# A change to a kernel

A Trainium2 kernel in raw Bass. Each change is traced through the code before it is run; then its result is given, and at the end why.

## The inputs

From the reference program:

~~~python
kernel_name = 'mk_macaron_d2_jaxref_r8_693ff9'
~~~

The reference program's inputs, by name, type and shape:

~~~text
L0_attn_hidden_states: float32 [4, 1024, 128]
L0_attn_in_proj_w: float32 [512, 128]
L0_attn_out_proj_w: float32 [128, 256]
L0_attn_conv_w_f: float32 [256, 4]
L0_attn_conv_b_f: float32 [256]
L0_attn_x_proj_w_f: float32 [40, 256]
L0_attn_dt_proj_w_f: float32 [256, 8]
L0_attn_dt_proj_b_f: float32 [256]
L0_attn_A_log_f: float32 [256, 16]
L0_attn_D_f: float32 [256]
L0_attn_conv_w_r: float32 [256, 4]
L0_attn_conv_b_r: float32 [256]
L0_attn_x_proj_w_r: float32 [40, 256]
L0_attn_dt_proj_w_r: float32 [256, 8]
L0_attn_dt_proj_b_r: float32 [256]
L0_attn_A_log_r: float32 [256, 16]
L0_attn_D_r: float32 [256]
L0_ffn_Wr1: float32 [128, 32]
L0_ffn_br1: float32 [32]
L0_ffn_Wr2: float32 [32, 8]
L0_ffn_br2: float32 [8]
L0_ffn_Ws1: float32 [128, 512]
L0_ffn_bs1: float32 [512]
L0_ffn_Ws2: float32 [512, 128]
L0_ffn_bs2: float32 [128]
L0_ffn_We1: float32 [8, 128, 512]
L0_ffn_be1: float32 [8, 512]
L0_ffn_We2: float32 [8, 512, 128]
L0_ffn_be2: float32 [8, 128]
L1_attn_w_in: float32 [384, 128]
L1_attn_b_in: float32 [384]
L1_attn_w_out: float32 [128, 128]
L1_attn_b_out: float32 [128]
L1_ffn_w1_w: float32 [512, 128]
L1_ffn_w1_s: float32 [512]
L1_ffn_w2_w: float32 [512, 128]
L1_ffn_w2_s: float32 [512]
L1_ffn_h1_w: float32 [512, 512]
L1_ffn_h1_s: float32 [512]
L1_ffn_h2_w: float32 [512, 512]
L1_ffn_h2_s: float32 [512]
L1_ffn_w3_w: float32 [128, 512]
L1_ffn_w3_s: float32 [128]
~~~

## The kernel

This version passes the check below. Parts that the changes do not touch are left out, as marked.

~~~python
from contextlib import ExitStack
import numpy as np
import concourse.bass as bass
from concourse import mybir
F32 = mybir.dt.float32
F32R = mybir.dt.float32r
ACT = mybir.ActivationFunctionType
ALU = mybir.AluOpType
AX = mybir.AxisListType.X
P = 128
NBATCH, SEQ = 4, 1024
TOKENS = NBATCH * SEQ
TILES = TOKENS // P
BLK = 512
NBLK = TOKENS // BLK
TPB = BLK // P
EPS = 1e-5
def wait(eng, sem, value):
    if not isinstance(value, int) or value > 0:
        eng.wait_ge(sem, value)
class Chain:
    def __init__(self, eng, sem, base=0):
        self.eng, self.sem, self.base, self.n = eng, sem, base, 0
    def step(self, ins):
        self.n += 1
        ins.then_inc(self.sem, 1)
        return ins
    def join(self):
        wait(self.eng, self.sem, self.base + self.n)
# ... lines 30 to 32 left out
    def sb(self, name, shape, dt=F32):
        return self.ctx.enter_context(self.nc.sbuf_tensor(f"{self.tag}_{name}", shape, dt))
    def ps(self, name, shape, dt=F32):
        return self.ctx.enter_context(self.nc.psum_tensor(f"{self.tag}_{name}", shape, dt))
    def sem(self, name):
        s = self.ctx.enter_context(self.nc.semaphore(f"{self.tag}_{name}"))
        self.sems.append(s)
        return s
# ... lines 41 to 49 left out
        last = dve.bn_stats(stats[:, t, :], x_tile(t))
# ... lines 51 to 54 left out
        last = dve.bn_aggr(mv[:, t, :], stats[:, t, :])
    return last
def moe_ffn(nc, tag, x, ident, w):
# ... lines 58 to 61 left out
    with ExitStack() as ctx:
        ph = Phase(nc, ctx, tag)
        sb, sem = ph.sb, ph.sem
# ... lines 65 to 83 left out
        xn = sb("xn", [P, TPB, P])
        xh, xl = sb("xh", [P, 2, BLK], F32R), sb("xl", [P, 2, BLK], F32R)
# ... lines 86 to 97 left out
        mx, sm, rs, top1, cm, top2, dd, tt, t1, wa, wb = map(g1, (
            "mx", "sm", "rs", "top1", "cm", "top2", "dd", "tt", "t1", "wa", "wb"))
# ... lines 100 to 109 left out
        s_pre = sem("pre")
# ... lines 111 to 113 left out
        s_xn = sem("xn")
        s_xT = sem("xT")
        s_xh, s_xl = sem("xh"), sem("xl")
        s_r1p, s_r1 = sem("r1p"), sem("r1")
        s_lg = sem("lg")
        s_gch = sem("gch")
# ... lines 120 to 130 left out
        s_aT, s_x = sem("aT"), sem("x")
        pieces = [(kind, j) for j in range(JOBS) for kind in (0, 1)]
        with nc.Block() as block:
# ... lines 134 to 294 left out
            def _(dve):
# ... lines 296 to 300 left out
                def normalize(b):
                    wait(dve, s_rstd, b + 1)
                    wait(dve, s_xT, b)
                    for t in range(TPB):
                        last = dve.tensor_scalar(xn[:, t, :], x[:, bass.ds((b * TPB + t) * P, P)],
                                                 mv[:, t, 0:1], rstd[:, t:t + 1], ALU.subtract, ALU.mult)
                    last.then_inc(s_xn, 1)
# ... lines 308 to 369 left out
                def update(b):
                    wait(dve, s_aT, b + 1)
                    xb = x[:, bass.ds(b * BLK, BLK)]
                    dve.scalar_tensor_tensor(xb, T[:], 0.5, xb, ALU.mult, ALU.add).then_inc(s_x, 1)
# ... lines 374 to 380 left out
                def total(b, par):
                    wait(dve, s_dn, JOBS * (b + 1))
                    wait(dve, s_acc, 7 * (b + 1))
                    dve.scalar_tensor_tensor(accf[:], Y[:, (par + E) % 2, :], bs2[:], acc[:],
                                             ALU.add, ALU.add).then_inc(s_yc, 1)
# ... lines 386 to 421 left out
                GATE = {(0, 0): (15,), (0, 1): (16,), (0, 2): (17,), (1, 0): (18, 19), (1, 1): (20, 21),
# ... lines 423 to 487 left out
def ternary_ffn(nc, tag, x, ident, w):
    KC = 4
# ... lines 490 to 492 left out
    with ExitStack() as ctx:
        ph = Phase(nc, ctx, tag)
        sb, sem = ph.sb, ph.sem
        NW = 2 + KC + KC + 1
        wh, wl = sb("wh", [P, NW, 512], F32R), sb("wl", [P, NW, 512], F32R)
# ... lines 498 to 503 left out
        xn = sb("xn", [P, TPB, P])
        xh, xl = sb("xh", [P, 2, BLK], F32R), sb("xl", [P, 2, BLK], F32R)
# ... lines 506 to 508 left out
        U = ph.ps("U", [P, 4, BLK])
        Y = ph.ps("Y", [P, 2, BLK])
        T = ph.ps("T", [P, BLK])
# ... lines 512 to 515 left out
        s_gch = sem("gch")
        s_mv, s_ve, s_rstd, s_xn = sem("mv"), sem("ve"), sem("rstd"), sem("xn")
        s_xT, s_xh, s_xl = sem("xT"), sem("xh"), sem("xl")
# ... lines 519 to 523 left out
        s_aT, s_x = sem("aT"), sem("x")
# ... lines 525 to 557 left out
                def passes(out, piece, c, a, rhs_h, rhs_l, start, stop):
                    c = slice(c * P, (c + 1) * P)
                    pe.matmul(out, wh[:, piece, c], rhs_h, start=start, stop=False)
                    pe.matmul(out, wl[:, piece, c], rhs_h, start=False, stop=False)
                    return pe.matmul(out, wh[:, piece, c], rhs_l, start=False, stop=stop)
# ... lines 563 to 722 left out
                def update(i, a):
                    wait(dve, s_aT, 2 * i + a + 1)
                    xb = x[:, bass.ds((2 * i + a) * BLK, BLK)]
                    dve.scalar_tensor_tensor(xb, T[:], 0.5, xb, ALU.mult, ALU.add).then_inc(s_x, 1)
# ... lines 727 to 770 left out
def mamba(nc, tag, x, ident, w):
    NS = 16
    DBC = 2 * 2 * NS
    DBL = DBC + 8
    HALF = 2
    NCH = SEQ // BLK
    TPS = SEQ // P
    PADW = 3
    PAIRS = 2 * NS * NCH
    UNITS = PAIRS * HALF
    PRE = 2 + 8
    with ExitStack() as ctx:
        ph = Phase(nc, ctx, tag)
        sb, sem = ph.sb, ph.sem
# ... lines 785 to 791 left out
        wo = sb("wo", [P, HALF, P])
# ... lines 793 to 797 left out
        xn = sb("xn", [P, TPS, P])
        xh, xl = sb("xh", [P, SEQ], F32R), sb("xl", [P, SEQ], F32R)
# ... lines 800 to 805 left out
        RING = 4
# ... lines 807 to 814 left out
        Y = ph.ps("Y", [P, 4, BLK])
        Bp = ph.ps("Bp", [P, 2, BLK])
        Cp = ph.ps("Cp", [P, BLK])
        O = ph.ps("O", [P, BLK])
        s_ld, s_sel = sem("ld"), sem("sel")
        s_cst, s_aexp, s_pre = sem("cst"), sem("aexp"), sem("pre")
        s_mv, s_ve, s_rstd = sem("mv"), sem("ve"), sem("rstd")
        s_gch = sem("gch")
        s_xn, s_pp = sem("xn"), sem("pp")
        s_xh, s_xl = sem("xh"), sem("xl")
# ... lines 825 to 833 left out
        s_o, s_x = sem("o"), sem("x")
# ... lines 835 to 844 left out
        def chunk(c):
            return slice(c * BLK, (c + 1) * BLK)
        with nc.Block() as block:
# ... lines 848 to 998 left out
            def _(dve):
                dve.wait_ge(s_cst, 3)
                ch = Chain(dve, s_gch)
                for t in range(TILES):
                    last = dve.bn_stats(stats[:, t, :], x[:, t * P:(t + 1) * P])
                ch.step(last)
                ch.join()
                for t in range(TILES):
                    last = dve.bn_aggr(mv[:, t, :], stats[:, t, :])
# ... lines 1008 to 1015 left out
                CONV, SPLIT, SOFT, GATE = 3, 1, 4, 2
                PER = 4 * CONV + 2 * SPLIT + 4 * SOFT + 4 * GATE
                def batch(i):
                    ch = Chain(dve, s_gch, 1 + PER * i)
                    for t in range(TPS):
                        last = dve.tensor_scalar(xn[:, t, :], x[:, bass.ds((i * TPS + t) * P, P)],
# ... lines 1022 to 1028 left out
                    for k in range(4):
# ... lines 1030 to 1032 left out
                        for s in range(4):
                            off = PADW - s if d == 0 else PADW + s
                            src = xpad[:, h, off:off + SEQ]
# ... lines 1036 to 1038 left out
                            else:
                                ins = dve.scalar_tensor_tensor(cv[:, k % 2, :], src, tap, cv[:, k % 2, :],
# ... lines 1041 to 1046 left out
                    for d in range(2):
# ... lines 1048 to 1050 left out
                        dve.tensor_tensor(bcs[32:64, d, :], dbl[32:64, d, :],
                                          bcs[32:64, d, :].bitcast(F32), ALU.subtract).then_inc(s_bcs, 1)
# ... lines 1053 to 1068 left out
                    for g in range(UNITS):
                        d, n, c, h = units[g]
                        G, Q = i * UNITS + g, i * PAIRS + g // 2
                        wait(dve, s_B, Q + 1)
                        dve.tensor_tensor(bx[:, g % RING, :], u[:, d, h, chunk(c)], Bp[:, (g // 2) % 2, :],
                                          ALU.mult).then_inc(s_bx, 1)
# ... lines 1075 to 1091 left out
                    for c in range(NCH):
                        wait(dve, s_o, NCH * i + c + 1)
                        xb = x[:, bass.ds(i * SEQ + c * BLK, BLK)]
                        dve.tensor_tensor(xb, xb, O[:], ALU.add).then_inc(s_x, 1)
                def scan(i, g):
                    d, n, c, h = units[g]
                    G = i * UNITS + g
                    wait(dve, s_dA, G + 1)
                    wait(dve, s_bx, G + 1)
                    wait(dve, s_hc, G - RING + 1)
# ... lines 1102 to 1104 left out
                    else:
                        wait(dve, s_scan, G - 1)
                        prev = (g - 2) % RING
                        init = H[:, prev, BLK - 1:BLK] if d == 0 else H[:, prev, 0:1]
                    if d == 0:
                        dve.tensor_tensor_scan(H[:, s, :], dA[:, s, :], bx[:, s, :], init, ALU.mult, ALU.add)\
                           .then_inc(s_scan, 1)
                    else:
                        dve.tensor_tensor_scan(H[:, s, ::-1], dA[:, s, ::-1], bx[:, s, ::-1], init,
                                               ALU.mult, ALU.add).then_inc(s_scan, 1)
                batch(0)
                with dve.Fori(1, NBATCH) as i:
                    batch(i)
            @block.gpsimd
            def _(pool):
# ... lines 1120 to 1124 left out
                pool.tensor_scalar(veps[:], mv[:, :, 1], EPS, None, ALU.add).then_inc(s_ve, 1)
                pool.wait_ge(s_ve, 1)
                pool.tensor_tensor(rstd[:], veps[:], mhalf[:], ALU.pow).then_inc(s_rstd, 1)
                def batch(i):
                    for g in range(UNITS):
                        G, Q = i * UNITS + g, i * PAIRS + g // 2
                        wait(pool, s_scan, G + 1)
                        wait(pool, s_cb, Q + 1)
                        wait(pool, s_y, G - RING + 1)
                        pool.tensor_tensor(hc[:, g % RING, :], H[:, g % RING, :], cb[:, (g // 2) % RING, :],
                                           ALU.mult).then_inc(s_hc, 1)
                batch(0)
                with pool.Fori(1, NBATCH) as i:
                    batch(i)
        ph.clear()
def attention(nc, tag, x, ident, w):
    GROUPS, GH = 4, 4
    HD = 8
# ... lines 1143 to 1166 stand in the diff
        NW = 2 * GROUPS
        wst = sb("wst", [P, NW, P])
        wh, wl = sb("wh", [P, NW, P], F32R), sb("wl", [P, NW, P], F32R)
        wvs = sb("wvs", [P, GROUPS * GH * VW])
        wvh, wvl = sb("wvh", [P, GROUPS * GH * VW], F32R), sb("wvl", [P, GROUPS * GH * VW], F32R)
        vb = sb("vb", [P, GROUPS * GH * VW])
        bias, scale, low = sb("bias", [P, NW]), sb("scale", [P, NW]), sb("low", [P, NW])
        bsc = sb("bsc", [P, NW])
# ... lines 1175 to 1180 stand in the diff
        veps, rstd = sb("veps", [P, TILES]), sb("rstd", [P, TILES])
# ... lines 1182 to 1188 stand in the diff
        pt = sb("pt", [P, PR, BLK])
        ov = sb("ov", [P, NCH, BLK])
        rs = sb("rs", [P, TPB, GH])
        on = sb("on", [P, TPS, P])
        oT = sb("oT", [P, NCH, BLK])
        att, pos = sb("att", [P, BLK]), sb("pos", [P, BLK])
        W = ph.ps("W", [P, 5, BLK])
        PV = ph.ps("PV", [P, NCH, BLK])
        M = ph.ps("M", [P, BLK])
# ... lines 1198 to 1214 stand in the diff
        def chunk(c):
            return slice(c * BLK, (c + 1) * BLK)
        def tile(t):
# ... lines 1218 to 1225 stand in the diff
                for dst, src in LOADS:
                    sp.dma_start(dst, src).then_inc(s_ld, 16)
            @block.tensor
            def _(pe):
                def passes(out, ah, al, bh, bl):
# ... lines 1231 to 1346 stand in the diff
                    for j in range(GH):
                        u = v * GH + j
                        n = (i * GROUPS + g) * NT * GH + u
                        wait(act, s_T, n + 1)
# ... lines 1351 to 1387 stand in the diff
                ch = Chain(dve, s_gch)
                for t in range(TILES):
                    last = dve.bn_stats(stats[:, t, :], x[:, tile(t)])
                ch.step(last)
                ch.join()
                for t in range(TILES):
                    last = dve.bn_aggr(mv[:, t, :], stats[:, t, :])
                last.then_inc(s_mv, 1)
                dve.tensor_tensor(bsc[:], bias[:], scale[:], ALU.mult)
                dve.tensor_copy(idr[:], ident[:])
                dve.tensor_copy(mneg[:], mask[:]).then_inc(s_pre, 1)
# ... lines 1399 to 1493 stand in the diff
                pool.memset(V[:], 0.0).then_inc(s_cst, 1)
                pool.memset(mt[:], 0.0).then_inc(s_cst, 1)
                pool.memset(zero[:], 0.0).then_inc(s_cst, 1)
                pool.wait_ge(s_cst, 4)
                pool.wait_ge(s_mv, 1)
# ... lines 1499 to 1515 stand in the diff
                def mask_step(i, g, v):
                    wait(pool, s_exp, ((i * GROUPS + g) * NT + v + 1) * GH)
                    pool.tensor_tensor(spare[:, DIAG.index(v) % 4:DIAG.index(v) % 4 + 1], zero[:, 0, 0:1], zero[:, 0, 0:1],
                                       ALU.add)
# ... lines 1520 to 1536 stand in the diff
    with ExitStack() as ctx:
        x = ctx.enter_context(nc.sbuf_tensor("x", [P, (TILES + PAD) * P], F32))
        ident = ctx.enter_context(nc.sbuf_tensor("ident", [P, P], F32))
        s_load = ctx.enter_context(nc.semaphore("load"))
        s_store = ctx.enter_context(nc.semaphore("store"))
        x_tiles = x[:, 0:TOKENS].rearrange("p (t c) -> p t c", t=TILES)
        with nc.Block() as block:
            @block.sync
            def _(sp):
                sp.dma_start(x_tiles, hidden.rearrange("b (t p) c -> p (b t) c", p=P)).then_inc(s_load, 16)
                sp.dma_start(ident[:], identity).then_inc(s_load, 16)
                sp.wait_ge(s_load, 32)
            @block.gpsimd
            def _(pool):
                pool.memset(x[:, TOKENS:], 0.0)
        moe_ffn(nc, "m0", x, ident, moe)
        mamba(nc, "a0", x, ident, mam)
        moe_ffn(nc, "m1", x, ident, moe)
        ternary_ffn(nc, "t0", x, ident, tern)
        attention(nc, "a1", x, ident, att)
        ternary_ffn(nc, "t1", x, ident, tern)
        with nc.Block() as block:
            @block.sync
            def _(sp):
# ... lines 1561 to 1564 left out
def moe_layout(inp):
    g = lambda n: inp["L0_ffn_" + n]
    E, H, HID = g("be2").shape[0], g("Wr1").shape[1], g("Ws1").shape[1]
# ... lines 1568 to 1619 left out
def attention_layout(inp):
    g = lambda n: inp["L1_attn_" + n]
    w_in, b_in = g("w_in"), g("b_in")
    HEADS, HD, GH, ROWS = 16, 8, 4, 32
    GROUPS = HEADS // GH
    wqk = np.zeros((P, 2, GROUPS, GH, ROWS), np.float32)
    bqk, low = np.zeros((2, GROUPS, GH, ROWS), np.float32), np.zeros((2, GROUPS, GH, ROWS), np.float32)
    scale = np.ones((2, GROUPS, GH, ROWS), np.float32)
    for kind in range(2):
# ... lines 1629 to 1636 left out
    scale[0] = np.float32(1.0 / np.sqrt(HD))
# ... lines 1638 to 1640 left out
    cols = lambda a: a.reshape(2 * GROUPS, P).T
# ... lines 1642 to 1655 left out
        return nc.dram_tensor(name, a.shape, mybir.dt.from_np(a.dtype), kind="ExternalInput").ap()
# ... lines 1657 to 1664 left out
~~~

## The check

Each version is built for the chip and then run in the instruction-level simulator with its race detector on. The run must end, and the outputs must be finite and agree with the reference within bounds. A version can fail by a data race, a semaphore race, a deadlock, NaN or inf, wrong values, a read of memory that it has not written, or a refusal by the build. The simulator fills memory that was never written with NaN and refuses most reads of bytes that still belong to an earlier tile.

## Change 1, to the kernel above

~~~diff
--- before.py
+++ after.py
@@ -1143,24 +1143,78 @@
     ROWS = P // GH
     NCH, TPS = SEQ // BLK, SEQ // P
     VW = HD + 1
-    NPP = NCH + 2 * GROUPS * NCH + TPS // 2
+    GV = GH * VW
     PR = 2 * GH
     SU = [(t, c, j) for t in range(TPS) for c in range(t // TPB + 1) for j in range(GH)]
     STEPS = [(c, kt) for c in range(NCH) for kt in range(TPB * (c + 1))]
     NS, NT = len(SU), len(STEPS)
     SPS = NS // NT
     DIAG = [v for v, (c, kt) in enumerate(STEPS) if kt >= TPB * c]
-    def m_uses(g):
+    def slot_uses(stage, g):
+        if stage == "tail":
+            return {3: ("norm", -1, 3, 1), 4: ("oT", -1, 0, 0), 5: ("oT", -1, 0, 1),
+                    6: ("O", -1, 0, 0), 7: ("O", -1, 0, 1)}
         uses = {}
-        if 0 <= g < GROUPS:
-            uses[1], uses[9] = ("max", g, 1), ("norm", g, 0)
-        if 0 <= g - 1 < GROUPS:
-            uses[3] = ("norm", g - 1, 1)
-        if g + 1 < GROUPS:
-            uses[7] = ("max", g + 1, 0)
+        if stage == "pre":
+            uses.update({-7: ("xT", 0, 0, 0), -6: ("xT", 0, 0, 1), -5: ("Q", 0, 0, 0), -4: ("Q", 0, 0, 1),
+                         -3: ("K", 0, 0, 0), -2: ("K", 0, 0, 1), -1: ("V", 0, 0, 0)})
+        else:
+            uses[1], uses[9] = ("max", 0, g, 1), ("norm", 0, g, 0)
+            if g:
+                uses[3] = ("norm", 0, g - 1, 1)
+            elif stage != "first":
+                uses[3] = ("norm", -1, 3, 1)
+        if stage != "last" or g + 2 < GROUPS:
+            rel, n = (g + 2) // GROUPS, (g + 2) % GROUPS
+            uses.update({0: ("Q", rel, n, 0), 2: ("Q", rel, n, 1), 4: ("K", rel, n, 0), 5: ("K", rel, n, 1),
+                         6: ("V", rel, n, 0)})
+        if stage != "last" or g + 1 < GROUPS:
+            uses[7] = ("max", (g + 1) // GROUPS, (g + 1) % GROUPS, 0)
+        if stage in ("mid", "last"):
+            if g == 0:
+                uses[8], uses[10], uses[11] = ("oT", -1, 0, 0), ("oT", -1, 0, 1), ("O", -1, 0, 0)
+            if g == 1:
+                uses[8] = ("O", -1, 0, 1)
+        if stage in ("first", "mid") and g == 1:
+            uses[10], uses[11] = ("xT", 1, 0, 0), ("xT", 1, 0, 1)
         return uses
-    M_ORDER = [u for g in range(-1, GROUPS + 1) for _, u in sorted(m_uses(g).items())]
-    NM = len(M_ORDER)
+    SLOTS = {"pre": [-1], "first": [0, 1, 2, 3], "mid": [0, 1, 2, 3], "last": [0, 1, 2, 3], "tail": [0]}
+    LIST = {st: [(g, v, u) for g in gs for v, u in sorted(slot_uses(st, g).items())]
+            for st, gs in SLOTS.items()}
+    WEIGHT = {"M": lambda k: 1, "D": lambda k: k not in ("Q", "K", "oT"), "A": lambda k: k in ("Q", "K", "oT"),
+              "C": lambda k: {"norm": 1, "O": 2}.get(k, 0)}
+    def total(w, stage, keep=lambda g, v: True):
+        return sum(int(WEIGHT[w](u[0])) for g, v, u in LIST[stage] if keep(g, v))
+    def base(w, stage, i):
+        if stage == "pre":
+            return 0
+        n = total(w, "pre")
+        if stage == "first":
+            return n
+        n += total(w, "first") + (i - 1) * total(w, "mid")
+        return n if stage != "tail" else n - total(w, "mid") + total(w, "last")
+    def through(w, stage, i, g, v):
+        if g >= SLOTS[stage][0]:
+            return base(w, stage, i) + total(w, stage, lambda gg, vv: (gg, vv) <= (g, v))
+        prev = {"first": "pre", "mid": "mid", "last": "mid", "tail": "last"}[stage]
+        last = SLOTS[prev][-1]
+        return base(w, stage, i) - total(w, prev, lambda gg, vv: gg == last and vv > v)
+    def steps(stage):
+        return range(-7, NT) if stage == "pre" else range(8) if stage == "tail" else range(NT)
+    def has_exp(stage):
+        return stage not in ("pre", "tail")
+    def has_max(stage, g):
+        return stage != "tail" and not (stage == "last" and g + 1 == GROUPS)
+    def all_slots(slot, eng):
+        slot("pre", 0, -1)
+        for g in range(GROUPS):
+            slot("first", 0, g)
+        with eng.Fori(1, NBATCH - 1) as i:
+            for g in range(GROUPS):
+                slot("mid", i, g)
+        for g in range(GROUPS):
+            slot("last", NBATCH - 1, g)
+        slot("tail", NBATCH, 0)
     with ExitStack() as ctx:
         ph = Phase(nc, ctx, tag)
         sb, sem = ph.sb, ph.sem
@@ -1175,6 +1229,7 @@
         wo, bo = sb("wo", [P, P]), sb("bo", [P, P])
         mask = sb("mask", [P, P])
         idr, mneg = sb("idr", [P, P], F32R), sb("mneg", [P, P], F32R)
+        stk = sb("stk", [P, 2, BLK])
         mhalf, zero = sb("mhalf", [P, TILES]), sb("zero", [P, TPB, GH])
         spare = sb("spare", [P, 4])
         stats, mv = sb("stats", [P, TILES, 6]), sb("mv", [P, TILES, 2])
@@ -1182,7 +1237,7 @@
         xn = sb("xn", [P, TPS, P])
         xh, xl = sb("xh", [P, SEQ], F32R), sb("xl", [P, SEQ], F32R)
         qf, qh = sb("qf", [P, 2, BLK]), sb("qh", [P, 2, BLK], F32R)
-        QK = sb("QK", [P, 2, GROUPS, SEQ], F32R)
+        Q, K = sb("Q", [P, GROUPS * GH, SEQ], F32R), sb("K", [P, GROUPS, SEQ], F32R)
         V = sb("V", [P, TPS, GROUPS * GH, ROWS])
         mx, mx0, mxh = sb("mx", [P, 2, TPS, GH]), sb("mx0", [P, 2, GH]), sb("mxh", [P, 2, TPB, GH], F32R)
         mt = sb("mt", [P, NCH, TPB, P])
@@ -1198,17 +1253,13 @@
         s_ld, s_cst, s_wh, s_pre = sem("ld"), sem("cst"), sem("wh"), sem("pre")
         s_mv, s_ve, s_rstd = sem("mv"), sem("ve"), sem("rstd")
         s_gch, s_pch = sem("gch"), sem("pch")
-        s_xn, s_pp = sem("xn"), sem("pp")
-        s_xh, s_xl = sem("xh"), sem("xl")
-        s_qf, s_qh, s_st = sem("qf"), sem("qh"), sem("st")
-        s_v = sem("v")
+        s_xn, s_xh = sem("xn"), sem("xh")
+        s_M, s_Md, s_Ma = sem("M"), sem("Md"), sem("Ma")
+        s_st, s_q = sem("st"), sem("q")
         s_S, s_max = sem("S"), sem("max")
         s_mx, s_sp = sem("mx"), sem("sp")
-        s_M, s_Mr = sem("M"), sem("Mr")
         s_T, s_exp, s_pm = sem("T"), sem("exp"), sem("pm")
         s_pv, s_ov = sem("pv"), sem("ov")
-        s_onT, s_oT = sem("onT"), sem("oTs")
-        s_o, s_x = sem("o"), sem("x")
         LOADS = ((wst[:], w["w_qk"]), (wvs[:], w["w_v"]), (vb[:], w["b_v"]), (bias[:], w["b_qk"]),
                  (scale[:], w["scale"]), (low[:], w["low"]), (wo[:], w["w_out"]), (bo[:], w["b_out"]),
                  (mask[:], w["mask"]))
@@ -1218,8 +1269,6 @@
             return slice(t * P, (t + 1) * P)
         def head(j):
             return slice(ROWS * j, ROWS * (j + 1))
-        def m_index(i, use):
-            return NM * i + M_ORDER.index(use)
         with nc.Block() as block:
             @block.sync
             def _(sp):
@@ -1231,116 +1280,100 @@
                     pe.matmul(out, ah, bh, start=True, stop=False)
                     pe.matmul(out, al, bh, start=False, stop=False)
                     return pe.matmul(out, ah, bl, start=False, stop=True)
-                def prologue(i):
-                    wait(pe, s_xn, i + 1)
-                    for c in range(NCH):
-                        for t in range(TPB):
-                            mm = pe.transpose(W[:, c, tile(t)], xn[:, TPB * c + t, :], ident[:])
-                        mm.then_inc(s_pp, 1)
-                    wait(pe, s_xl, 2 * i + 2)
-                    n = NCH
-                    for k in range(NW):
-                        for c in range(NCH):
-                            if n >= 6:
-                                wait(pe, s_qf, 16 * i + n - 5)
-                            passes(W[:, n % 4, :], wh[:, k, :], wl[:, k, :], xh[:, chunk(c)], xl[:, chunk(c)])\
-                                .then_inc(s_pp, 1)
-                            n += 1
-                    for k in range(TPS // 2):
-                        wait(pe, s_qf, 16 * i + n - 5)
-                        for a in range(2):
-                            t = tile(2 * k + a)
-                            mm = passes(W[:, n % 4, a * GROUPS * GH * VW:(a + 1) * GROUPS * GH * VW],
-                                        xh[:, t], xl[:, t], wvh[:], wvl[:])
-                        mm.then_inc(s_pp, 1)
-                        n += 1
-                def max_unit(i, g, s):
+                def max_unit(G, g, s):
                     t, c, j = SU[s]
-                    n = (i * GROUPS + g) * NS + s
+                    n = G * NS + s
                     cols = min(BLK, (t + 1) * P - c * BLK)
                     diag = c == t // TPB
                     wait(pe, s_max, n - 1)
                     out = W[:, s % 2, 0:cols]
-                    mm = pe.matmul(out, QK[head(j), 0, g, tile(t)], QK[head(j), 1, g, c * BLK:c * BLK + cols],
+                    mm = pe.matmul(out, Q[:, g * GH + j, tile(t)], K[:, g, c * BLK:c * BLK + cols],
                                    start=True, stop=not diag)
                     if diag:
                         mm = pe.matmul(W[:, s % 2, cols - P:cols], idr[:], mneg[:], start=False, stop=True)
                     mm.then_inc(s_S, 1)
-                def exp_step(i, g, v):
+                def exp_unit(stage, i, g, v, j):
+                    c, kt = STEPS[v]
+                    r = max(0, kt - TPB * c)
+                    if kt == 0 and j == 0:
+                        wait(pe, s_Md, through("D", stage, i, g, 1) if c else through("D", stage, i, g - 1, 7))
+                    u = v * GH + j
+                    n = (i * GROUPS + g) * NT * GH + u
+                    wait(pe, s_exp, n - 2)
+                    pe.matmul(W[:, 2 + u % 3, 0:BLK - r * P], K[:, g, tile(kt)],
+                              Q[:, g * GH + j, c * BLK + r * P:(c + 1) * BLK],
+                              start=True, stop=True).then_inc(s_T, 1)
+                def value_step(G, g, v):
                     c, kt = STEPS[v]
                     r = max(0, kt - TPB * c)
                     if kt == 0:
-                        wait(pe, s_Mr, m_index(i, ("max", g, c)) + 1)
+                        wait(pe, s_ov, 2 * (G - 1) + c + 1)
                     for j in range(GH):
                         u = v * GH + j
-                        n = (i * GROUPS + g) * NT * GH + u
-                        wait(pe, s_exp, n - 2)
-                        pe.matmul(W[:, 2 + u % 3, 0:BLK - r * P], QK[head(j), 1, g, tile(kt)],
-                                  QK[head(j), 0, g, c * BLK + r * P:(c + 1) * BLK],
-                                  start=True, stop=True).then_inc(s_T, 1)
-                def value_step(i, g, v):
-                    c, kt = STEPS[v]
-                    r = max(0, kt - TPB * c)
-                    if kt == 0:
-                        wait(pe, s_ov, 8 * i + 2 * (g - 1) + c + 1)
-                    for j in range(GH):
-                        u = v * GH + j
-                        n = (i * GROUPS + g) * NT * GH + u
+                        n = G * NT * GH + u
                         if v in DIAG:
-                            wait(pe, s_pm, (i * GROUPS + g) * len(DIAG) + DIAG.index(v) + 1)
+                            wait(pe, s_pm, G * len(DIAG) + DIAG.index(v) + 1)
                         else:
                             wait(pe, s_exp, n + 1)
                         pe.matmul(PV[head(j), c, r * P:], V[:, kt, g * GH + j, :], pt[:, u % PR, 0:BLK - r * P],
                                   start=kt == 0, stop=kt == TPB * (c + 1) - 1).then_inc(s_pv, 1)
-                def m_use(i, use):
-                    kind, g, c = use
-                    if kind == "max":
-                        wait(pe, s_sp, 8 * i + 2 * g + c + 1)
+                def m_use(stage, i, g, v, use):
+                    kind, rel, n, c = use
+                    G = (i + rel) * GROUPS + n
+                    wait(pe, s_Md, through("D", stage, i, g, v - 1))
+                    wait(pe, s_Ma, through("A", stage, i, g, v - 1))
+                    if kind in ("max", "norm", "xT", "oT"):
+                        if kind == "max":
+                            wait(pe, s_sp, 2 * G + c + 1)
+                            src = [mt[:, c, t, :] for t in range(TPB)]
+                        elif kind == "norm":
+                            wait(pe, s_ov, 2 * G + c + 1)
+                            src = [ov[:, c, tile(t)] for t in range(TPB)]
+                        elif kind == "xT":
+                            wait(pe, s_xn, i + rel + 1)
+                            src = [xn[:, TPB * c + t, :] for t in range(TPB)]
+                        else:
+                            src = [on[:, TPB * c + t, :] for t in range(TPB)]
+                        for t in range(TPB):
+                            mm = pe.transpose(M[:, tile(t)], src[t], ident[:])
+                    elif kind in ("Q", "K"):
+                        k = n if kind == "Q" else GROUPS + n
+                        mm = passes(M[:], wh[:, k, :], wl[:, k, :], xh[:, chunk(c)], xl[:, chunk(c)])
+                    elif kind == "V":
+                        f = slice(n * GV, (n + 1) * GV)
+                        for t in range(TPS):
+                            mm = passes(M[:, t * GV:(t + 1) * GV], xh[:, tile(t)], xl[:, tile(t)],
+                                        wvh[:, f], wvl[:, f])
                     else:
-                        wait(pe, s_ov, 8 * i + 2 * g + c + 1)
-                    wait(pe, s_Mr, m_index(i, use))
-                    for t in range(TPB):
-                        src = mt[:, c, t, :] if kind == "max" else ov[:, c, tile(t)]
-                        mm = pe.transpose(M[:, tile(t)], src, ident[:])
+                        for t in range(TPB):
+                            mm = pe.matmul(M[:, tile(t)], oT[:, c, tile(t)], wo[:], start=True, stop=True)
                     mm.then_inc(s_M, 1)
-                def batch(i):
-                    prologue(i)
-                    wait(pe, s_st, 16 * (i + 1))
-                    wait(pe, s_v, (TPS // 2) * (i + 1))
-                    for g in range(-1, GROUPS + 1):
-                        uses = m_uses(g)
-                        for v in range(NT):
-                            if 0 <= g < GROUPS:
-                                exp_step(i, g, v)
-                            if g + 1 < GROUPS:
-                                for s in range(SPS * v, SPS * (v + 1)):
-                                    max_unit(i, g + 1, s)
-                            if v in uses:
-                                m_use(i, uses[v])
-                            if 0 < v and 0 <= g < GROUPS:
-                                value_step(i, g, v - 1)
-                            if v == 0 and 0 <= g - 1:
-                                value_step(i, g - 1, NT - 1)
-                    wait(pe, s_Mr, NM * (i + 1))
-                    for c in range(NCH):
-                        for t in range(TPB):
-                            mm = pe.transpose(W[:, 2 + c, tile(t)], on[:, TPB * c + t, :], ident[:])
-                        mm.then_inc(s_onT, 1)
-                    for c in range(NCH):
-                        wait(pe, s_oT, 2 * i + c + 1)
-                        for t in range(TPB):
-                            mm = pe.matmul(W[:, c, tile(t)], oT[:, c, tile(t)], wo[:], start=True, stop=True)
-                        mm.then_inc(s_o, 1)
+                def slot(stage, i, g):
+                    G = i * GROUPS + g
+                    uses = slot_uses(stage, g)
+                    for v in steps(stage):
+                        for j in range(GH):
+                            if has_exp(stage):
+                                exp_unit(stage, i, g, v, j)
+                            if has_max(stage, g) and v >= 0:
+                                if v == 0 and j == 0:
+                                    wait(pe, s_q, 2 * G + 4)
+                                    wait(pe, s_st, 4 * G + 8)
+                                max_unit(G + 1, (g + 1) % GROUPS, SPS * v + j)
+                        if v in uses:
+                            m_use(stage, i, g, v, uses[v])
+                        if v > 0 and has_exp(stage):
+                            value_step(G, g, v - 1)
+                        if v == 0 and stage != "pre" and (stage, g) != ("first", 0):
+                            value_step(G - 1, (g - 1) % GROUPS, NT - 1)
                 pe.wait_ge(s_pre, 3)
-                batch(0)
-                with pe.Fori(1, NBATCH) as i:
-                    batch(i)
+                all_slots(slot, pe)
             @block.scalar
             def _(act):
                 act.wait_ge(s_ld, 16 * len(LOADS))
                 act.activation(wh[:], wst[:], ACT.Copy).then_inc(s_wh, 1)
                 act.activation(wvh[:], wvs[:], ACT.Copy).then_inc(s_wh, 1)
-                act.wait_ge(s_pre, 3)
+                act.wait_ge(s_pre, 4)
                 def exp_step(i, g, v):
                     c, kt = STEPS[v]
                     r = max(0, kt - TPB * c)
@@ -1351,37 +1384,50 @@
                         wait(act, s_pv, n - PR + 1)
                         act.activation(pt[:, u % PR, 0:BLK - r * P], W[:, 2 + u % 3, 0:BLK - r * P],
                                        ACT.Exp).then_inc(s_exp, 1)
-                def take_out(i, g, c):
-                    wait(act, s_pv, ((i * GROUPS + g) * NT + (TPB if c == 0 else NT)) * GH)
-                    if g:
-                        wait(act, s_M, m_index(i, ("norm", g - 1, c)) + 1)
+                def take_out(stage, i, g, c):
+                    G = i * GROUPS + g - c
+                    wait(act, s_pv, (G * NT + (TPB if c == 0 else NT)) * GH)
+                    if not (isinstance(G, int) and G == 0):
+                        wait(act, s_M, through("M", stage, i, g - 1, 9 if c == 0 else 3))
                     act.activation(ov[:, c, :], PV[:, c, :], ACT.Copy).then_inc(s_ov, 1)
-                def batch(i):
-                    for c in range(NCH):
-                        wait(act, s_pp, NPP * i + c + 1)
-                        act.activation(xh[:, chunk(c)], W[:, c, :], ACT.Copy).then_inc(s_xh, 1)
-                    for k in range(NW):
-                        for c in range(NCH):
-                            m = 2 * k + c
-                            n = NCH + m
-                            wait(act, s_pp, NPP * i + n + 1)
-                            wait(act, s_st, 16 * i + m - 1)
-                            act.activation(qf[:, m % 2, :], W[:, n % 4, :], ACT.Identity,
-                                           bias=bsc[:, k:k + 1], scale=scale[:, k:k + 1]).then_inc(s_qf, 1)
-                    for g in range(GROUPS + 1):
-                        for v in range(NT):
-                            if g < GROUPS:
-                                exp_step(i, g, v)
-                            if v == 5 and g < GROUPS:
-                                take_out(i, g, 0)
-                            if v == 1 and g:
-                                take_out(i, g - 1, 1)
-                    for c in range(NCH):
-                        wait(act, s_onT, 2 * i + c + 1)
-                        act.activation(oT[:, c, :], W[:, 2 + c, :], ACT.Copy).then_inc(s_oT, 1)
-                batch(0)
-                with act.Fori(1, NBATCH) as i:
-                    batch(i)
+                def m_read(stage, i, g, v, use):
+                    kind, rel, n, c = use
+                    if kind not in ("Q", "K", "oT", "xT"):
+                        return
+                    wait(act, s_M, through("M", stage, i, g, v))
+                    if kind == "xT":
+                        act.activation(xh[:, chunk(c)], M[:], ACT.Copy).then_inc(s_xh, 1)
+                    elif kind == "oT":
+                        act.activation(oT[:, c, :], M[:], ACT.Copy).then_inc(s_Ma, 1)
+                    else:
+                        G = (i + rel) * GROUPS + n
+                        m, k = (c, n) if kind == "Q" else (2 + c, GROUPS + n)
+                        wait(act, s_st, 4 * G + m - 1)
+                        act.activation(qf[:, m % 2, :], M[:], ACT.Identity,
+                                       bias=bsc[:, k:k + 1], scale=scale[:, k:k + 1])
+                        act.activation(qh[:, m % 2, :], M[:], ACT.Identity,
+                                       bias=bsc[:, k:k + 1], scale=scale[:, k:k + 1]).then_inc(s_Ma, 1)
+                def queries(i, use):
+                    kind, rel, n, c = use
+                    G = (i + rel) * GROUPS + n
+                    wait(act, s_st, 4 * G + c + 1)
+                    for j in range(GH):
+                        last = act.activation(Q[head(j), n * GH + j, chunk(c)], stk[head(j), c, :], ACT.Copy)
+                    last.then_inc(s_q, 1)
+                def slot(stage, i, g):
+                    uses = slot_uses(stage, g)
+                    for v in steps(stage):
+                        if has_exp(stage):
+                            exp_step(i, g, v)
+                        if v == 5 and has_exp(stage):
+                            take_out(stage, i, g, 0)
+                        if v == 1 and stage != "pre" and (stage, g) != ("first", 0):
+                            take_out(stage, i, g, 1)
+                        if v in uses:
+                            m_read(stage, i, g, v, uses[v])
+                        if v - 2 in uses and uses[v - 2][0] == "Q":
+                            queries(i, uses[v - 2])
+                all_slots(slot, act)
             @block.vector
             def _(dve):
                 dve.wait_ge(s_ld, 16 * len(LOADS))
@@ -1399,95 +1445,102 @@
                 dve.wait_ge(s_wh, 2)
                 dve.tensor_tensor(wl[:], wst[:], wh[:].bitcast(F32), ALU.subtract).then_inc(s_pre, 1)
                 dve.tensor_tensor(wvl[:], wvs[:], wvh[:].bitcast(F32), ALU.subtract).then_inc(s_pre, 1)
+                dve.memset(Q[:].bitcast(F32), 0.0).then_inc(s_pre, 1)
                 dve.wait_ge(s_cst, 4)
                 dve.wait_ge(s_rstd, 1)
-                PER = 8 * 1 + NCH * 3
-                def max_unit(i, g, s):
+                def max_unit(G, g, s):
                     t, c, j = SU[s]
-                    n = (i * GROUPS + g) * NS + s
+                    n = G * NS + s
                     wait(dve, s_S, n + 1)
                     if s == 0:
-                        wait(dve, s_sp, 8 * i + 2 * (g - 1))
+                        wait(dve, s_sp, 2 * (G - 1))
                     last = c == t // TPB
                     dst = mx[:, g % 2, t, j:j + 1] if last else mx0[:, t % 2, j:j + 1]
                     dve.tensor_reduce(dst, W[:, s % 2, 0:min(BLK, (t + 1) * P - c * BLK)], AX, ALU.max)\
                        .then_inc(s_max, 1)
-                def both_chunks(i, g, t):
+                def both_chunks(G, g, t):
                     n = max(s for s in range(NS) if SU[s][0] == t)
-                    wait(dve, s_max, (i * GROUPS + g) * NS + n + 1)
+                    wait(dve, s_max, G * NS + n + 1)
                     dve.tensor_tensor(mx[:, g % 2, t, :], mx[:, g % 2, t, :], mx0[:, t % 2, :], ALU.max)\
                        .then_inc(s_mx, 1)
-                def m_use(i, use, ch):
-                    kind, g, c = use
-                    wait(dve, s_M, m_index(i, use) + 1)
+                def m_read(stage, i, g, v, use, ch):
+                    kind, rel, n, c = use
+                    if kind in ("Q", "K", "oT"):
+                        return
+                    wait(dve, s_M, through("M", stage, i, g, v))
+                    if kind == "xT":
+                        wait(dve, s_xh, 2 * (i + rel) + c + 1)
+                        dve.tensor_tensor(xl[:, chunk(c)], M[:], xh[:, chunk(c)].bitcast(F32), ALU.subtract)\
+                           .then_inc(s_Md, 1)
+                        return
                     if kind == "max":
-                        q = QK[:, 0, g, chunk(c)]
-                        dve.tensor_tensor(q, q.bitcast(F32), M[:], ALU.add).then_inc(s_Mr, 1)
-                    else:
+                        for j in range(GH):
+                            q = Q[head(j), n * GH + j, chunk(c)]
+                            last = dve.tensor_tensor(q, q.bitcast(F32), M[head(j), :], ALU.add)
+                    elif kind == "norm":
                         m4 = M[:].rearrange("p (t j r) -> p t j r", t=TPB, j=GH)
                         ch.step(dve.reciprocal(rs[:], m4[:, :, :, HD]))
                         ch.join()
-                        out = on[:, TPB * c:TPB * (c + 1), g * GH * HD:(g + 1) * GH * HD]
-                        dve.tensor_tensor(out.rearrange("p t (j d) -> p t j d", j=GH), m4[:, :, :, 0:HD],
-                                          rs[:].unsqueeze(3).broadcast_to((P, TPB, GH, HD)), ALU.mult)\
-                           .then_inc(s_Mr, 1)
-                def batch(i):
-                    ch = Chain(dve, s_gch, 1 + PER * i)
+                        out = on[:, TPB * c:TPB * (c + 1), n * GH * HD:(n + 1) * GH * HD]
+                        last = dve.tensor_tensor(out.rearrange("p t (j d) -> p t j d", j=GH), m4[:, :, :, 0:HD],
+                                                 rs[:].unsqueeze(3).broadcast_to((P, TPB, GH, HD)), ALU.mult)
+                    elif kind == "V":
+                        last = dve.tensor_tensor(V[:, :, n * GH:(n + 1) * GH, 0:VW],
+                                                 M[:, 0:TPS * GV].rearrange("p (t h e) -> p t h e", t=TPS, e=VW),
+                                                 vb[:, n * GV:(n + 1) * GV].rearrange("p (h e) -> p h e", e=VW)
+                                                 .unsqueeze(1).broadcast_to((P, TPS, GH, VW)), ALU.add)
+                    else:
+                        xb = x[:, bass.ds((i + rel) * SEQ + c * BLK, BLK)]
+                        ch.step(dve.tensor_tensor(att[:].rearrange("p (t f) -> p t f", t=TPB),
+                                                  M[:].rearrange("p (t f) -> p t f", t=TPB),
+                                                  bo[:].unsqueeze(1).broadcast_to((P, TPB, P)), ALU.add))
+                        ch.join()
+                        ch.step(dve.scalar_tensor_tensor(pos[:], att[:], 0.0, xb, ALU.max, ALU.add))
+                        ch.join()
+                        last = dve.scalar_tensor_tensor(xb, att[:], 0.0, pos[:], ALU.min, ALU.add)
+                    last.then_inc(s_Md, 1)
+                def stack(stage, i, g, v, use):
+                    kind, rel, n, c = use
+                    G = (i + rel) * GROUPS + n
+                    m, k = (c, n) if kind == "Q" else (2 + c, GROUPS + n)
+                    wait(dve, s_Ma, through("A", stage, i, g, v))
+                    if kind == "Q":
+                        wait(dve, s_q, 2 * (G - 1) + c + 1)
+                        out = stk[:, c, :]
+                    else:
+                        out = K[:, n, chunk(c)]
+                    dve.scalar_tensor_tensor(out, qh[:, m % 2, :].bitcast(F32), low[:, k:k + 1],
+                                             qf[:, m % 2, :], ALU.mult, ALU.add).then_inc(s_st, 1)
+                def normalize(i):
                     for t in range(TPS):
                         last = dve.tensor_scalar(xn[:, t, :], x[:, bass.ds((i * TPS + t) * P, P)],
                                                  mv[:, bass.ds(i * TPS + t, 1), 0:1].rearrange("p a b -> p (a b)"),
                                                  rstd[:, bass.ds(i * TPS + t, 1)], ALU.subtract, ALU.mult)
                     last.then_inc(s_xn, 1)
-                    for c in range(NCH):
-                        wait(dve, s_xh, 2 * i + c + 1)
-                        dve.tensor_tensor(xl[:, chunk(c)], W[:, c, :], xh[:, chunk(c)].bitcast(F32),
-                                          ALU.subtract).then_inc(s_xl, 1)
-                    for m in range(2 * NW + 1):
-                        if m < 2 * NW:
-                            wait(dve, s_qf, 16 * i + m + 1)
-                            dve.tensor_copy(qh[:, m % 2, :], qf[:, m % 2, :]).then_inc(s_qh, 1)
-                        if m:
-                            k, c, s = (m - 1) // 2, (m - 1) % 2, (m - 1) % 2
-                            wait(dve, s_qh, 16 * i + m)
-                            dve.scalar_tensor_tensor(QK[:, k // GROUPS, k % GROUPS, chunk(c)],
-                                                     qh[:, s, :].bitcast(F32), low[:, k:k + 1], qf[:, s, :],
-                                                     ALU.mult, ALU.add).then_inc(s_st, 1)
-                    for k in range(TPS // 2):
-                        n = NCH + 2 * NW + k
-                        wait(dve, s_pp, NPP * i + n + 1)
-                        for a in range(2):
-                            src = W[:, n % 4, a * GROUPS * GH * VW:(a + 1) * GROUPS * GH * VW]
-                            last = dve.tensor_tensor(V[:, 2 * k + a, :, 0:VW],
-                                                     src.rearrange("p (h e) -> p h e", e=VW),
-                                                     vb[:].rearrange("p (h e) -> p h e", e=VW), ALU.add)
-                        last.then_inc(s_v, 1)
-                    for g in range(-1, GROUPS + 1):
-                        uses = m_uses(g)
-                        for v in range(NT):
-                            if v - 1 in uses:
-                                m_use(i, uses[v - 1], ch)
-                            if g + 1 < GROUPS:
-                                for s in range(SPS * v, SPS * (v + 1)):
-                                    max_unit(i, g + 1, s)
-                                    t = SU[s][0]
-                                    if t > TPB and SU[s - 1][0] == t - 1:
-                                        both_chunks(i, g + 1, t - 1)
-                        if g + 1 < GROUPS:
-                            both_chunks(i, g + 1, TPS - 1)
-                    for c in range(NCH):
-                        wait(dve, s_o, 2 * i + c + 1)
-                        ch.step(dve.tensor_tensor(att[:].rearrange("p (t f) -> p t f", t=TPB),
-                                                  W[:, c, :].rearrange("p (t f) -> p t f", t=TPB),
-                                                  bo[:].unsqueeze(1).broadcast_to((P, TPB, P)), ALU.add))
-                        ch.join()
-                        xb = x[:, bass.ds(i * SEQ + c * BLK, BLK)]
-                        ch.step(dve.scalar_tensor_tensor(pos[:], att[:], 0.0, xb, ALU.max, ALU.add))
-                        ch.join()
-                        ch.step(dve.scalar_tensor_tensor(xb, att[:], 0.0, pos[:], ALU.min, ALU.add))
-                        ch.join()
-                batch(0)
-                with dve.Fori(1, NBATCH) as i:
-                    batch(i)
+                def slot(stage, i, g):
+                    G = i * GROUPS + g
+                    uses = slot_uses(stage, g)
+                    if g == SLOTS[stage][0]:
+                        chain[0] = Chain(dve, s_gch, 1 + base("C", stage, i))
+                    if stage == "pre":
+                        normalize(0)
+                    for v in steps(stage):
+                        if has_max(stage, g) and v >= 0:
+                            for s in range(SPS * v, SPS * (v + 1)):
+                                max_unit(G + 1, (g + 1) % GROUPS, s)
+                                t = SU[s][0]
+                                if t > TPB and SU[s - 1][0] == t - 1:
+                                    both_chunks(G + 1, (g + 1) % GROUPS, t - 1)
+                        if v - 1 in uses and uses[v - 1][0] in ("Q", "K"):
+                            stack(stage, i, g, v - 1, uses[v - 1])
+                        if v in uses:
+                            m_read(stage, i, g, v, uses[v], chain[0])
+                        if v == 8 and g == 1 and stage in ("first", "mid"):
+                            normalize(i + 1)
+                    if has_max(stage, g):
+                        both_chunks(G + 1, (g + 1) % GROUPS, TPS - 1)
+                chain = [None]
+                all_slots(slot, dve)
             @block.gpsimd
             def _(pool):
                 pool.memset(mhalf[:], -0.5).then_inc(s_cst, 1)
@@ -1499,17 +1552,17 @@
                 pool.tensor_scalar(veps[:], mv[:, :, 1], EPS, None, ALU.add).then_inc(s_ve, 1)
                 pool.wait_ge(s_ve, 1)
                 pool.tensor_tensor(rstd[:], veps[:], mhalf[:], ALU.pow).then_inc(s_rstd, 1)
-                def split_max(i, g, c):
+                def split_max(stage, i, slot, G, g, c):
                     if c == 0:
-                        wait(pool, s_max, (i * GROUPS + g) * NS + TPB * GH)
+                        wait(pool, s_max, G * NS + TPB * GH)
                     else:
-                        wait(pool, s_mx, (i * GROUPS + g + 1) * TPB)
-                    if g:
-                        wait(pool, s_M, m_index(i, ("max", g - 1, c)) + 1)
+                        wait(pool, s_mx, (G + 1) * TPB)
+                    if not (isinstance(G, int) and G == 0):
+                        wait(pool, s_M, through("M", stage, i, slot - 1, 1 if c else 7))
                     src = mx[:, g % 2, TPB * c:TPB * (c + 1), :]
                     m4 = mt[:, c, :, :].rearrange("p t (j r) -> p t j r", j=GH)
                     pool.tensor_tensor(mxh[:, c, :, :], src, zero[:], ALU.add).then_inc(s_pch, 1)
-                    wait(pool, s_pch, 8 * i + 2 * g + c + 1)
+                    wait(pool, s_pch, 2 * G + c + 1)
                     high = mxh[:, c, :, :].bitcast(F32)
                     pool.tensor_tensor(m4[:, :, :, 3 * HD], zero[:], high, ALU.subtract)
                     pool.tensor_tensor(m4[:, :, :, 3 * HD + 1], high, src, ALU.subtract).then_inc(s_sp, 1)
@@ -1520,17 +1573,18 @@
                     d = pt[:, (v % 2) * GH:(v % 2 + 1) * GH, 0:P]
                     pool.affine_select(out=d, in_=d, compare_op=ALU.is_ge, fill=0.0, base=0,
                                        pattern=[[0, GH], [1, P]], channel_multiplier=-1).then_inc(s_pm, 1)
-                def batch(i):
-                    split_max(i, 0, 0)
-                    for g in range(GROUPS):
-                        split_max(i, g, 1)
-                        for v in DIAG:
-                            if v == DIAG[TPB] and g + 1 < GROUPS:
-                                split_max(i, g + 1, 0)
+                def slot(stage, i, g):
+                    G = i * GROUPS + g
+                    if has_exp(stage):
+                        split_max(stage, i, g, G, g, 1)
+                        for v in DIAG[:TPB]:
                             mask_step(i, g, v)
-                batch(0)
-                with pool.Fori(1, NBATCH) as i:
-                    batch(i)
+                    if has_max(stage, g):
+                        split_max(stage, i, g, G + 1, (g + 1) % GROUPS, 0)
+                    if has_exp(stage):
+                        for v in DIAG[TPB:]:
+                            mask_step(i, g, v)
+                all_slots(slot, pool)
         ph.clear()
 def macaron_program(nc, hidden, identity, out, moe, mam, tern, att):
     PAD = 2 * TPB
~~~

### Trace

**Step 1. The diff in order.**
- Tables: `m_uses`, `M_ORDER` go; `slot_uses`, `LIST`, `WEIGHT`, `base`, `through`, `all_slots` schedule PSUM bank `M` over stages pre, first, mid (i = 1, 2), last, tail.
- Buffers: `stk` [P,2,512] added; `QK` becomes `Q` [P,16,1024] and `K` [P,4,1024].
- Semaphores: `s_Md`, `s_Ma`, `s_q` replace `s_pp`, `s_xl`, `s_qf`, `s_qh`, `s_v`, `s_Mr`, `s_onT`, `s_oT`, `s_o`, `s_x`.
- PE: the prologue and epilogue move from `W` into `M`; scores contract 128 rows of zero-padded `Q`.
- ACT: writes `qf`, `qh`, `xh`, `oT`, and scatters `stk` to `Q`.
- DVE: Q memset, `stack`, per-head max addition, V, output, `normalize`.
- Pool: `split_max` and the masks follow the slots.

**Step 2. Space.** KiB per partition: x 20, ident 0.5, wst/wh/wl 12, the four v-weight buffers 2.25, wo/bo/mask/idr/mneg 2.5, stk 4, xn 4, xh/xl 8, qf/qh 8, Q 64, K 16, V 16, mt 4, pt 16, ov 4, on 4, oT 4, att/pos 4, and about 2 of small buffers. The sum is about 195. The Trainium skill's SBUF page leaves about 208 usable, a margin of over 12. PSUM is 5 + 2 + 1 = 8 banks.

**Step 3. Counts.** TPS = 8, NT = 12, NS = 48, SPS = 4 = GH, so `SPS * v + j` covers every unit. V takes `TPS*GV` = 288 columns of `M`, inside one bank. Do the three-matmul groups in that bank harm one another? Each closes before the next opens; the Trainium skill's PSUM page says `first_mm` clears bits and not data, so earlier columns stay.

**Step 4. `through` across stages.** Does the tail base agree? With i = 4: pre + first + 3·mid − mid + last = pre + first + 2·mid + last, and mid runs twice. For g = 0 the look-back reads slot 3 of the previous stage. Mid at i = 1 follows first but uses "mid": slot 3 in both has 0,1,2,3,4,5,6,7,9, so the subtraction agrees. Tail looks at "last" slot 3, which holds 1, 3, 9. All agree.

**Step 5. Bank `M`.** Every `m_use` waits `s_Md` and `s_Ma` through v−1. Q, K and oT are released by ACT after both its reads (`qf`, then `qh` with the increment). `xT` has two readers: ACT increments `s_xh`, then DVE waits `s_xh, 2*(i+rel)+c+1`, reads `M`, and increments `s_Md`; that one increment covers both. No bank conflict remains.

**Step 6. Q, K and stacks.** Pre, group 0: `s_st` is 1, 2 for Q and 3, 4 for K. ACT's guard `4*G+m-1` gives −1, 0, 1, 2, so the half of qf/qh last used two stacks earlier is free. For G = 1, m = 0 it waits 3, which is K0 of group 0, in the same half. `stk` waits `s_q, 2*(G-1)+c+1`, the scatter of the previous group. PE waits `2*G+4` and `4*G+8` before group G+1; at G = −1 these are 2 and 4, produced at v ≤ −1.

Who wrote the zero rows of `Q`? `dve.memset(Q[:].bitcast(F32), 0.0)` is the fourth `s_pre` increment, and ACT waits 4 before its first scatter. PE waits only 3, but reads Q after `s_q`, so it follows too. `K` is written on all 128 rows, so the padded products are finite zeros. The memset through an F32 view of an F32R buffer is the one operand whose build check is unseen.

**Step 7. Can `Q` be overwritten early?** Group (g+2)%4 is rebuilt in slot G; its old use was group G−2, whose scores ended in slot G−2. ACT writes only after `s_st`, itself after `s_M` of slot G. The Trainium skill states that matmuls complete in program order, so the old reads have ended. `K` closes by the same chain, and V too: the last value step of G−2 runs at v = 0 of slot G−1, while V is written at v = 6 of slot G.

The max addition to chunk 0 comes at v = 7. Max units still to come have s ≥ 28, hence t ≥ 4, in chunk 1. Scores wait `through("D", stage, i, g - 1, 7)` for chunk 0 and `(g, 1)` for chunk 1. Both match the slots of "max".

**Step 8. Batch overlap.** `xT` for i+1 stands at g = 1, v = 10 and 11, after Q3/K3/V3 at v ≤ 6, so `xh` and `xl` are free. `normalize(i+1)` runs at v = 8 and gives `s_xn` = i+2, the value waited for. In the old `on`, chunk 0 is transposed at v = 8 before the new norm at v = 9, and chunk 1 at v = 10 before slot 1, v = 3. O waits `s_Ma` for `oT`. Then x of batch i−1 is updated in slots 0 and 1 of batch i, or in the tail with `i+rel` = 3. The statistics were taken before any such write.

**Step 9. `ov`, `PV`, `mt`.** `take_out` with c = 1 in slot g takes group g−1 and waits M through (g−1, 3), the norm of group g−2; with c = 0 it waits (g−1, 9). `s_ov` counts 2G+c+1 in that order. `split_max` waits (slot−1, 7) or (slot−1, 1), the transposes that last read `mt`. `mx` waits `s_sp, 2*(G-1)`, both halves of G−2. For group 0 the `isinstance` test skips the wait, as nothing precedes it.

**Step 10. DVE read-after-write.** norm joins after the reciprocal; O joins after `att` and after `pos`. The `C` weights are 1 and 2, and chain bases follow `base("C")`; pre contributes none. Reuse of `att` is ordered by `s_Md`, then PE, then `s_M`. The four max additions touch disjoint heads on 32-row starts, with one PSUM input each.

**Step 11. Is there a cycle?** At v = 1 ACT's exp needs the old step 11, issued by PE at the end of v = 0, which needs only the previous slot's masks. `take_out` at v = 5 needs value step 3, issued at v = 4. PE's max use at v = 7 needs `split_max`, which Pool reaches after masks 0 to 3 and `s_max` through v = 3. At v = 11 a PE max unit needs DVE past xT of v = 10, which needs ACT's `xh` at v = 10; ACT's exps there need value step 8 from PE's v = 9. Each wait points backwards. In the tail, PE's value step at v = 0, ACT's take-out at v = 1, norm 3, oT 4 and 5, O 6 and 7 are in order. No cycle is seen.

**Step 12. Weighing.** No fault was followed to failure. The riskiest new access is the in-place rebuild of `Q` while later groups are in flight; `wait(act, s_st, 4 * G + c + 1)`, standing behind `s_M`, closes it. The residual risk lies in the F32R memset view and in symbolic expressions with `i - 1`. The forecast is a pass.

Verdict before the run: it passes the check (chance of passing: 83 in 100).

### Result

The version passed the check.

## Why change 1 passed

A near version deadlocked:

~~~text
DeadlockException: Deadlock detected!
simulate(): machine quiescent with 10 timeline(s) still parked — deadlock:
  Core 0: DVE waits for an instruction of its own.
  The program has branches, so an instruction said to be still to come may never run.
  Core 0: DVE is stuck at I-28097 (TensorTensor, kernel.py:1485): a1_gch (Sem245) is 21 and must be >= 23. DVE I-28091 (Reciprocal, kernel.py:1482) adds 1 on each pass of its loop, and DVE is stuck in that loop at I-28097; 28 more instructions would add to it.
[cut]
~~~

From that version to this one:

~~~diff
--- before.py
+++ after.py
@@ -1183,5 +1183,5 @@
             for st, gs in SLOTS.items()}
     WEIGHT = {"M": lambda k: 1, "D": lambda k: k not in ("Q", "K", "oT"), "A": lambda k: k in ("Q", "K", "oT"),
-              "C": lambda k: {"norm": 1, "O": 3}.get(k, 0)}
+              "C": lambda k: {"norm": 1, "O": 2}.get(k, 0)}
     def total(w, stage, keep=lambda g, v: True):
         return sum(int(WEIGHT[w](u[0])) for g, v, u in LIST[stage] if keep(g, v))
~~~

The easiest place to break was the DVE chain on `s_gch`. `ch.join()` waits for an absolute value, `1 + base("C", stage, i)` plus the chain's own steps, so the "C" weight must equal the increments each use really makes. Rule from the code: "norm" steps once (the reciprocal); "O" steps twice (`att`, `pos`), because its last instruction goes to `last.then_inc(s_Md, 1)`. Hence `{"norm": 1, "O": 2}`.

Counts: the statistics add 1. Stage "first" has 7 norms, giving 8. A "mid" pass has 8 norms and 2 O uses, so 12 increments, giving 20 after i = 1.

The near version weighted "O" as 3, so a "mid" pass was taken to be 14. At i = 2 its chain base was 1 + 7 + 14 = 22, and the join after the first reciprocal asked for 23. The semaphore had reached 20 + 1 = 21. That is the message: `a1_gch` "is 21 and must be >= 23", with DVE at the TensorTensor after the Reciprocal. DVE waited for increments that stand behind its own wait.

With weight 2 that base is 20 and the join asks for 21, which is there. Stage "last" then starts at 1 + 7 + 24 = 32, also the real count. Bank `M` and the `Q` rebuild are closed by the `s_Md`, `s_Ma` and `s_st` waits.

The trace in hindsight. The forecast was right. Step 10 touches the deciding place, "The `C` weights are 1 and 2", but does not count the increments per stage against `base("C")`; the sum is 7 for "first" and 12 for each "mid" pass.

Step 4's "For g = 0 the look-back reads slot 3 of the previous stage" does not hold for "first": its previous stage "pre" has only slot −1, which `SLOTS[prev][-1]` selects. Step 5 is false in "Q, K and oT are released by ACT after both its reads": "oT" has one read, one activation that carries the increment. Step 7's "have s ≥ 28" is true but loose: both PE and DVE have already issued units 28 to 31 when they reach the use at v = 7, so 32 is the first still to come; t ≥ 4 still holds.

The result settles for build and simulator the F32R memset view and the expressions with `i - 1`. A chip run is not run.

To carry over. When semaphore waits use absolute bases computed from a table of weights across loop stages, count the increments each kind of use really makes on that semaphore, leaving out a last instruction that increments another one, and compare the sum for a full loop pass with the base at the second trip.
